# A change to a kernel

A Trainium2 kernel in raw Bass for eight cores. Each change is traced through the code before it is run; then its result is given, and at the end why.

## The inputs

From the reference program:

~~~python
kernel_name = 'mk_prb_d1_jaxref_2048_5a4065'
def setup_inputs(seed: int = 0):
    np.random.seed(seed)
    _w = jnp.asarray
    def _L0_attn_setup():
        import jax, jax.numpy as jnp
        import numpy as np
        NUM_HEADS = 16
        LN_EPS = 1e-05
        def _rope(x):
            S, D = (x.shape[-2], x.shape[-1])
            rot = D // 2
            inv_freq = 1.0 / 10000.0 ** (jnp.arange(0, rot, 2, dtype=jnp.float32) / rot)
            ang = jnp.arange(S, dtype=jnp.float32)[:, None] * inv_freq[None, :]
            ang = jnp.repeat(ang, 2, axis=-1)
            cos, sin = (jnp.cos(ang), jnp.sin(ang))
            xr, xp = (x[..., :rot], x[..., rot:])
            x1, x2 = (xr[..., 0::2], xr[..., 1::2])
            rot_half = jnp.stack((-x2, x1), axis=-1).reshape(xr.shape)
            xr = xr * cos + rot_half * sin
            return jnp.concatenate([xr, xp], axis=-1)
        key = jax.random.key(seed)
        k1, k2, k3 = jax.random.split(key, 3)
        B, S, D = (4, 2048, 2048)
        X = jax.random.normal(k1, (B, S, D), dtype=jnp.float32)
        ln_w = jnp.ones((D,), dtype=jnp.float32)
        ln_b = jnp.zeros((D,), dtype=jnp.float32)
        W_in = jax.random.normal(k2, (D, 3 * D), dtype=jnp.float32) * 0.02
        W_out = jax.random.normal(k3, (D, D), dtype=jnp.float32) * 0.02
        return {'X': X, 'ln_w': ln_w, 'ln_b': ln_b, 'W_in': W_in, 'W_out': W_out}
    _L0_attn_in = _L0_attn_setup()
    def _L0_ffn_setup():
        import jax, jax.numpy as jnp
        import numpy as np
        ZERO_POINT = 128.0
        def _dequant(wq, scale):
            return (wq.astype(jnp.float32) - ZERO_POINT) * scale[:, None]
        key = jax.random.key(seed)
        ks = jax.random.split(key, 7)
        H, I = (2048, 8192)
        B, S = (2, 2048)
        hidden_state = jax.random.normal(ks[0], (B, S, H), dtype=jnp.float32)
        gate_w = jax.random.randint(ks[1], (I, H), 0, 256, dtype=jnp.int32)
        up_w = jax.random.randint(ks[2], (I, H), 0, 256, dtype=jnp.int32)
        down_w = jax.random.randint(ks[3], (H, I), 0, 256, dtype=jnp.int32)
        gate_scale = jax.random.uniform(ks[4], (I,), dtype=jnp.float32) * 0.02
        up_scale = jax.random.uniform(ks[5], (I,), dtype=jnp.float32) * 0.02
        down_scale = jax.random.uniform(ks[6], (H,), dtype=jnp.float32) * 0.02
        return {'hidden_state': hidden_state, 'gate_w': gate_w, 'gate_scale': gate_scale, 'up_w': up_w, 'up_scale': up_scale, 'down_w': down_w, 'down_scale': down_scale}
    _L0_ffn_in = _L0_ffn_setup()
    _d = {
        "L0_attn_X": _L0_attn_in["X"],
        "L0_attn_ln_w": _L0_attn_in["ln_w"],
        "L0_attn_ln_b": _L0_attn_in["ln_b"],
        "L0_attn_W_in": _L0_attn_in["W_in"],
        "L0_attn_W_out": _L0_attn_in["W_out"],
        "L0_ffn_gate_w": _L0_ffn_in["gate_w"],
        "L0_ffn_gate_scale": _L0_ffn_in["gate_scale"],
        "L0_ffn_up_w": _L0_ffn_in["up_w"],
        "L0_ffn_up_scale": _L0_ffn_in["up_scale"],
        "L0_ffn_down_w": _L0_ffn_in["down_w"],
        "L0_ffn_down_scale": _L0_ffn_in["down_scale"],
    }
    _x0 = _d["L0_attn_X"]
    _d["L0_attn_X"] = jax.random.normal(jax.random.fold_in(jax.random.key(seed), 1), (4, 2048, 2048), dtype=_x0.dtype)
    del _x0
    return _d
~~~

## The kernel

This version passes the check below. Parts that the changes do not touch are left out, as marked.

~~~python
import math
from contextlib import ExitStack
import numpy as np
import ml_dtypes
import concourse.bass as bass
import concourse.mybir as mybir
from concourse.bass_utils import run_bass_kernel_spmd
F32 = mybir.dt.float32
BF16 = mybir.dt.bfloat16
F16 = mybir.dt.float16
AF = mybir.ActivationFunctionType
ALU = mybir.AluOpType
# ... lines 13 to 17 left out
NTO = 8
# ... lines 19 to 33 left out
PLACE = [{t: i for i, t in enumerate(ts)} for ts in TILES]
# ... lines 35 to 40 left out
def plan_of(p):
    work = []
    for i, (kind, t) in enumerate(TILES[p]):
# ... lines 44 to 58 left out
LATE = [8, 9] + EARLY + [3, 6] + list(range(10, 32))
# ... lines 60 to 63 left out
class Program:
    def __init__(self, nc, st):
# ... lines 66 to 70 left out
        din("wip", [24, 128, 4096], F32)
        din("wop", [4, 128, 8192], F32)
# ... lines 73 to 89 left out
        def at(name, shape, dtype, offset):
            return nc.alloc_sbuf_tensor_at(name, shape, dtype, offset=offset)
        c = 16512
        self.gsc = at("gsc_sb", [128, NI], F32, c)
        self.usc = at("usc_sb", [128, NI], F32, c + 256)
        self.ones_bb = at("ones_bb", [128, 128], BF16, c + 512)
        self.n128 = at("n128_c", [128, 1], F32, c + 768)
        self.dsc = at("dsc_sb", [128, ND], F32, c + 1792)
        self.rstd = at("rstd_sb", [128, NT], F32, c + 2816)
        self.nmr = at("nmr_sb", [128, NT], F32, c + 2880)
        self.r1p = at("r1p", [128, NT], F32, c + 2944)
        self.eps_c = at("eps_c", [128, 1], F32, c + 3008)
        self.lnw = at("lnw_sb", [128, ND], F32, c + 3072)
        self.lnb = at("lnb_sb", [128, ND], F32, c + 3136)
        self.pm = at("pm_sb", [128, 128], BF16, c + 3200)
        self.idf = at("idf_sb", [128, 128], F32, c + 3456)
        self.ones_f = at("ones_f", [128, 128], F32, c + 3968)
        self.bst = at("bst", [128, 4, 4, 6], F32, c + 4480)
        self.mv = at("mv", [128, NT, 2], F32, c + 4864)
        self.lnv = at("lnv", [128, NT], F32, c + 4992)
        self.rsq = at("rsq", [128, NT], F32, c + 5120)
        self.v1 = at("v1", [128, NT], F32, c + 5184)
        self.ln2 = at("ln2", [128, NT], F32, c + 5248)
        self.r2 = at("r2", [128, NT], F32, c + 5312)
        self.ir2 = at("ir2", [128, NT], F32, c + 5376)
        self.sc = at("sc", [128, NT], F32, c + 5440)
        self.nm = at("nm", [128, NT], F32, c + 5504)
        self.mx = at("mx", [128, 2, 6], F32, c + 5568)
        self.qm = at("qm", [128, 2], F32, c + 5632)
        self.km = at("km", [128, 2], F32, c + 5664)
        self.biasc = [at(f"biasc{i}", [128, 2], F32, c + 5696 + 32 * i) for i in range(2)]
        a = 22272
        self.xn2 = [at(f"xn2_{k}", [128, ND * 512], BF16, a + 16384 * k) for k in range(4)]
        self.cos = at("cos_sb", [128, S], F32, 87808)
        self.sin = at("sin_sb", [128, S], F32, 96000)
        self.k2 = [at(f"k2_{i}", [128, 2 * S], BF16, 104192 + 8192 * i) for i in range(2)]
# ... lines 126 to 132 stand in the diff
        self.rb = at("rb", [128, 512], F32, 206592)
        self.rraw = [at(f"rraw{i}", [128, 512], BF16, 208640 + 1024 * i) for i in range(2)]
        self.ra = [at(f"ra{i}", [128, 512], F32, 210688 + 2048 * i) for i in range(2)]
        self.rs = at("rs", [128, 512], F32, 214784)
        self.sqb = at("sqb", [128, 1024], BF16, 216832)
        self.ctx = [at(f"ctx{i}", [128, 2 * 1024], BF16, 218880 + 4096 * i) for i in range(2)]
        xt_at = [a + 32768, a + 40960, a + 49152, a + 57344, 177920, 186112, 194304, 112384,
                 a + 49152, a + 57344, 177920, 186112, 194304, 112384, 136960, 218880]
        self.xt = [at(f"xt{t}", [128, D], F32, o) for t, o in enumerate(xt_at)]
        self.xnst = [at("xnst0", [128, 8, 512], F16, 136960), at("xnst1", [128, 8, 512], F16, 218880)]
        self.bt = [at(f"bt{i}", [128, 128], F32, 202496 + 512 * i) for i in range(4)]
# ... lines 144 to 151 stand in the diff
        self.wbt = [at(f"wbt{i}", [128, 128], F32, 227072 + 512 * i) for i in range(4)]
        self.raw = [at(f"raw{i}", [128, 4096], F16, o) for i, o in enumerate((55040, 63232, a, a + 8192))]
        self.wsum = [at(f"wsum{i}", [128, 4096], F16, o) for i, o in enumerate((218880, 38656))]
        self.ca = [at(f"ca{i}", [128, 512], F32, 46848 + 2048 * i) for i in range(2)]
        self.cb = [at(f"cb{i}", [128, 512], F32, 50944 + 2048 * i) for i in range(2)]
        self.cc = at("cc", [128, 512], F32, 71424)
        self.hop = at("hop", [128, 7 * 512], BF16, 73472)
        self.h12 = at("h12", [128, 512], BF16, 80640)
        self.xtt = at("xtt", [128, 512], F32, 81664)
        self.hb = [at(f"hb{i}", [128, 7 * 2048], BF16, 153344 + 28672 * i) for i in range(2)]
        self.dw = [at(f"dw{i}", [128, 4096], F16, o) for i, o in enumerate(
            (55040, 63232, a, a + 8192, 38656, 46848, 71424, 79616))]
        self.da = [at(f"da{i}", [128, 512], F32, 210688 + 2048 * i) for i in range(2)]
        self.db = [at(f"db{i}", [128, 512], F32, 214784 + 2048 * i) for i in range(2)]
        self.dd = [at(f"dd{i}", [128, 512], F32, 218880 + 2048 * i) for i in range(2)]
        self.bank = [nc.alloc_psum_tensor(f"bank{i}", [128, 512], F32) for i in range(8)]
        b = self.bank
        self.pj = b[0:2]
        self.pst = b[2:6]
        self.psc = b[2:4]
        self.pcx = b[4:6]
        self.ptu = b[6]
        self.pmi = b[7]
        self.po = b[0:2]
        self.pgu = [b[2:4], b[4:6]]
        self.pdn = [[b[0:2], b[6:8]], [b[2:4], b[4:6]]]
        sem = lambda name: st.enter_context(nc.semaphore(name))
        self.s_const = [sem(f"s_const{i}") for i in range(9)]
        self.s_vconst = sem("s_vconst")
        self.s_ldx = [sem(f"s_ldx{i}") for i in range(16)]
        self.s_bs = sem("s_bs")
        self.s_mv = sem("s_mv")
        self.s_aself = sem("s_aself")
        self.s_vself = sem("s_vself")
        self.s_rs = sem("s_rs")
        self.s_v1 = sem("s_v1")
        self.s_r2 = sem("s_r2")
        self.s_sc = sem("s_sc")
        self.s_xha = sem("s_xha")
        self.s_xhp = sem("s_xhp")
        self.s_bt = sem("s_bt")
        self.s_bT = sem("s_bT")
        self.s_ri = sem("s_ri")
        self.s_tr = sem("s_tr")
# ... lines 196 to 203 stand in the diff
        self.s_ta = sem("s_ta")
        self.s_ts = sem("s_ts")
        self.s_ro = sem("s_ro")
        self.s_sq = sem("s_sq")
        self.s_nm = sem("s_nm")
        self.s_nr = sem("s_nr")
        self.s_bi = sem("s_bi")
        self.s_ms = sem("s_ms")
        self.s_ex = sem("s_ex")
        self.s_av = sem("s_av")
        self.s_sm = sem("s_sm")
        self.s_es = sem("s_es")
        self.s_dn = sem("s_dn")
        self.s_rc = sem("s_rc")
# ... lines 218 to 225 stand in the diff
        self.s_pp = sem("s_pp")
        self.s_poa = sem("s_poa")
        self.s_xl = [sem(f"s_xl{i}") for i in range(4)]
        self.s_r1p = sem("s_r1p")
        self.s_wbt = sem("s_wbt")
        self.s_wT = sem("s_wT")
        self.s_wr = sem("s_wr")
        self.s_xop = sem("s_xop")
        self.s_lr = [sem(f"s_lr{i}") for i in range(4)]
        self.s_gp = {k: sem(f"s_gp{k}") for k in ORDER}
        self.s_gcp = sem("s_gcp")
        self.s_sil = sem("s_sil")
        self.s_fin = sem("s_fin")
        self.s_h12 = sem("s_h12")
        self.s_ws = sem("s_ws")
        self.s_hop = sem("s_hop")
        self.s_hp = sem("s_hp")
        self.s_hst = sem("s_hst")
        self.s_xt = sem("s_xt")
        self.s_xa = sem("s_xa")
        self.s_dl = [sem(f"s_dl{i}") for i in range(8)]
        self.s_hl = [[sem(f"s_hl{i}_{k}") for k in range(7)] for i in range(2)]
        self.s_dc = sem("s_dc")
        self.s_dS = sem("s_dS")
        self.s_dp = {k: sem(f"s_dp{k}") for k in ORDER}
        self.s_dca = sem("s_dca")
        self.s_dcb = sem("s_dcb")
        self.s_dcd = sem("s_dcd")
        self.s_da11 = sem("s_da11")
        self.s_da12 = sem("s_da12")
        self.s_da21 = sem("s_da21")
        self.s_da22 = sem("s_da22")
        self.s_dpa = sem("s_dpa")
        self.s_dpb = sem("s_dpb")
        self.s_dpd = sem("s_dpd")
        self.s_st = sem("s_st")
        self.nv = 0
        self.na = 0
    def tile(self, i):
        return self.acc[:, i * 512:i * 512 + 512]
    def evicted(self, p, tile):
        return 28 * p + PLACE[p][tile] + 1
    def turned(self, p, tile):
        return 6 * p + TURNS[p].index(tile) + 1
    def sync(self, e):
        d = self.d
        self.load_x(e, 0)
        for i, (name, dst) in enumerate([("lnwc", self.lnw), ("lnbc", self.lnb), ("idf", self.idf)]):
# ... lines 274 to 286 stand in the diff
        self.spill_x(e, 0)
        e.wait_ge(self.s_tr, 32)
        for t in (10, 11, 12, 13):
            self.load_x(e, t)
        self.spill_x(e, 1)
        e.wait_ge(self.s_xd[0], 32)
# ... lines 293 to 333 stand in the diff
        e.wait_ge(self.s_po, 32)
        for m in range(2, 4):
            self.load_gu(e, m)
        for j in range(32):
            if j:
                e.wait_ge(self.s_xa, 3 * j)
            e.dma_start(out=self.xtt[:, :], in_=d["xtp"][j // 2, :, j % 2 * 512:j % 2 * 512 + 512]
                        ).then_inc(self.s_xt, 16)
            for m in (2 * j + 4, 2 * j + 5):
                if m < 64:
                    e.wait_ge(self.s_gp[4], m - 3)
                    self.load_gu(e, m)
            if j == 31:
                self.first_down(e)
            e.wait_ge(self.s_hop, 4 * j + 4)
            e.wait_ge(self.s_hp, 3 * j + 3)
            e.dma_start(out=d["hops"][j, :, :, :], in_=self.hop[:, :].rearrange("p (k t) -> p k t", k=7)
                        ).then_inc(self.s_hst, 16)
        e.wait_ge(self.s_gp[4], 64)
        e.wait_ge(self.s_xa, 96)
        for m in range(2, 64):
            if m >= 8:
                e.wait_ge(self.s_dp[4], m - 7)
            if m == 6:
                e.wait_ge(self.s_hst, 16 * 32)
            self.load_dw(e, m)
            part = m % 8 - 2
            if m == 2:
                e.wait_ge(self.s_hst, 16 * 8)
            if m < 8:
                for k in LATER[part]:
                    self.load_h(e, 1, k)
            elif m >= 18 and part >= 0:
                for k in LATER[part]:
                    e.wait_ge(self.s_dp[k], m - part - 10)
                    self.load_h(e, m // 8, k)
        for q in range(8):
            m = 56 + q
            e.wait_ge(self.s_da12, m + 1)
            e.wait_ge(self.s_dpa, m + 1)
            self.store(e, 2 * q)
            e.wait_ge(self.s_da21, m + 1)
            e.wait_ge(self.s_dpd, m + 1)
            self.store(e, 2 * q + 1)
        e.wait_ge(self.s_st, 16 * 16)
    def first_down(self, e):
        for m in range(2):
            self.load_dw(e, m)
        for k in (1, 2, 6, 5):
            e.wait_ge(self.s_gp[k], 64)
        e.wait_ge(self.s_hst, 16 * 4)
        for k in ORDER:
            self.load_h(e, 0, k)
    def load_dw(self, e, m):
        e.dma_start(out=self.dw[m % 8][:, 0:2048], in_=self.d["dwq"][m, :, :]).then_inc(self.s_dl[m % 8], 16)
    def load_h(self, e, r, k):
        e.dma_start(out=self.hb[r % 2][:, XOP[k] * 2048:XOP[k] * 2048 + 2048].rearrange("p (j t) -> p j t", j=4),
                    in_=self.d["hops"][4 * r:4 * r + 4, :, XOP[k], :].rearrange("j p t -> p j t")
                    ).then_inc(self.s_hl[r % 2][XOP[k]], 16)
    def store(self, e, cb):
        e.dma_start(out=self.d["out"][cb * 128:(cb + 1) * 128, :], in_=self.acc[:, cb * 1024:(cb + 1) * 1024]
# ... lines 395 to 407 stand in the diff
            e.dma_start(out=self.d["xns"][:, 8 * q:8 * q + 8, k * 512:(k + 1) * 512], in_=self.xnst[q][:, :, :]
                        ).then_inc(self.s_xd[q], 16)
    def spill_ctx(self, e, h):
        e.wait_ge(self.s_cx, 2 * h + 2)
        e.dma_start(out=self.d["ctxs"][h, :, :], in_=self.ctx[h // 2 % 2][:, (h % 2) * 1024:(h % 2 + 1) * 1024]
# ... lines 413 to 423 stand in the diff
        self.first_tensor(e)
        self.attn_tensor(e)
        self.out_tensor(e)
        self.ffn_tensor(e)
    def first_tensor(self, e):
        e.wait_ge(self.s_const[2], 16)
        e.wait_ge(self.s_vconst, 4)
        for k in range(4):
            if k < 2:
                e.wait_ge(self.s_bt, 4 * k + 4)
                if k:
                    e.wait_ge(self.s_ri, k)
                for i in range(4):
                    m = e.transpose(self.pmi[:, i * 128:(i + 1) * 128], self.bt[i][:, :], self.idf[:, :])
                m.then_inc(self.s_bT, 1)
            if k == 0:
                e.wait_ge(self.s_xha, 4)
            else:
                e.wait_ge(self.s_xhp, 4 * k)
            for c in range(ND):
                n = 16 * k + c
                if n >= 4:
                    e.wait_ge(self.s_te, n - 3)
                    if n - 4 < 32:
                        e.wait_ge(self.s_tn, n - 3)
                for i in range(4):
                    m = e.transpose(self.pst[n % 4][:, i * 128:(i + 1) * 128],
                                    self.xt[4 * k + i][:, c * 128:(c + 1) * 128], self.idf[:, :])
                m.then_inc(self.s_tr, 1)
            for i, (kind, t) in enumerate(TILES[0]):
# ... lines 454 to 460 stand in the diff
                    self.proj_tensor(e, 0, i, c)
                if kind[1:] == "P":
                    self.turn_tensor(e, 0, TURNS[0].index((kind[0] + "R", t)))
                if kind == "V" and t in (8, 9, 10, 11):
                    for j in (2 * (t - 8), 2 * (t - 8) + 1):
                        self.norm_tensor(e, 0, j)
        for j in range(8, 12):
            self.norm_tensor(e, 0, j)
    def proj_tensor(self, e, p, i, c):
        kind, t = TILES[p][i]
        n = 28 * p + i
        if c == 0 and n >= 2:
            e.wait_ge(self.s_ev, n - 1)
        if kind == "V":
            m = e.matmul(self.pj[n % 2][:, 0:256],
                         self.xn2[t // 4][:, c * 512 + (t % 4) * 128:c * 512 + (t % 4) * 128 + 128],
                         self.wbf[2][:, c * 256:c * 256 + 256], start=(c == 0), stop=(c == ND - 1))
        else:
            half = 128 if kind[1] == "P" else 0
            m = e.matmul(self.pj[n % 2][:, :],
                         self.wbf[0 if kind[0] == "Q" else 1][:, c * 256 + half:c * 256 + half + 128],
                         self.xn2[t][:, c * 512:c * 512 + 512], start=(c == 0), stop=(c == ND - 1))
        if c == ND - 1:
            m.then_inc(self.s_pj, 1)
    def turn_tensor(self, e, p, r):
        n = 6 * p + r
        e.wait_ge(self.s_ev, self.evicted(p, TURNS[p][r]))
        if p == 0 and r == 0:
            e.wait_ge(self.s_const[3], 16)
        if n:
            e.wait_ge(self.s_ts, n)
        if p and r == 0:
# ... lines 493 to 499 left out
                e.wait_ge(self.s_nr, j)
            else:
                e.wait_ge(self.s_ri, 2)
        elif NORM_TURN[j]:
            if j == 4:
                e.wait_ge(self.s_ts, 6 * p + 6)
            else:
                e.wait_ge(self.s_nr, 12 * p + (j if j == 11 else j - 1))
        elif j in (0, 5):
            e.wait_ge(self.s_rc, 4 * (p - 1) + (1 if j == 0 else 2))
        else:
            e.wait_ge(self.s_nr, 12 * p + (j if j < 4 else j - 1))
        e.matmul(self.nbank(p, j)[:, :], self.ones_bb[:, :], self.sqb[:, (j % 2) * 512:(j % 2) * 512 + 512],
                 start=True, stop=True).then_inc(self.s_nm, 1)
    def nbank(self, p, j):
        return self.ptu if p and NORM_TURN[j] else self.pmi
    def attn_tensor(self, e):
        for n in range(64 * 8):
            g, s = n // 64, n % 64
            hh, qg, kb = s // 32, s // 16 % 2, s % 16
            if s == 0:
                e.wait_ge(self.s_ro, 6 * g + 6)
                e.wait_ge(self.s_ev, max(self.evicted(g, ("QP", 1)), self.evicted(g, ("KP", 3))))
            if n >= 2:
                e.wait_ge(self.s_ex, n - 1)
            else:
                e.wait_ge(self.s_te, 64)
            e.matmul(self.psc[n % 2][:, :], self.k2[g % 2][:, hh * 2048 + kb * 128:hh * 2048 + (kb + 1) * 128],
                     self.q2[g % 2][:, hh * 1024 + qg * 512:hh * 1024 + qg * 512 + 512],
                     start=True, stop=True).then_inc(self.s_ms, 1)
            if g < 7:
                p = g + 1
                for what in PLAN[p][s]:
# ... lines 533 to 543 stand in the diff
                    else:
                        self.norm_tensor(e, p, what[1])
            else:
                for k, h in FILL[s]:
                    self.early_tensor(e, k, h)
            if n >= 2:
                self.context_tensor(e, n - 2)
            if kb == DEN_STEP[g] and n >= 16:
                self.den_tensor(e, n // 16 - 1)
        self.context_tensor(e, 510)
        self.context_tensor(e, 511)
    def context_tensor(self, e, m):
        g, u, kb = m // 64, m // 16, m % 16
        hh = m % 64 // 32
        e.wait_ge(self.s_ex, m + 1)
        if m % 64 < 16:
            e.wait_ge(self.s_ev, self.evicted(g, ("V", kb)))
        if kb == 0 and u >= 2:
            e.wait_ge(self.s_cx, u - 1)
        e.matmul(self.pcx[u % 2][:, :], self.v2[g % 2][:, kb * 256 + hh * 128:kb * 256 + (hh + 1) * 128],
                 self.ebig[:, kb * 512:kb * 512 + 512], start=(kb == 0), stop=(kb == 15)).then_inc(self.s_av, 1)
    def den_tensor(self, e, u):
        e.wait_ge(self.s_es, u + 1)
        if u:
            e.wait_ge(self.s_rc, u)
        p = u // 4 + 1
        if u == 0:
            e.wait_ge(self.s_nr, 12)
        elif p < 8 and u % 4 in (1, 2):
            e.wait_ge(self.s_nr, 12 * p + (4 if u % 4 == 1 else 10))
        e.matmul(self.pmi[:, :], self.ones_f[:, :], self.es[u % 2][:, :], start=True, stop=True
                 ).then_inc(self.s_dn, 1)
    def early_tensor(self, e, k, h):
        if h == 0:
# ... lines 578 to 584 stand in the diff
        m = e.matmul(self.po[k % 2][:, :], self.wob[0][:, h * 512 + tb // 2 * 128:h * 512 + tb // 2 * 128 + 128],
                     self.ctxf[:, h * 1024 + tb % 2 * 512:h * 1024 + tb % 2 * 512 + 512],
                     start=(h == 0), stop=(h == 13))
# ... lines 588 to 594 stand in the diff
        self.den_tensor(e, 31)
        e.wait_ge(self.s_pp, 6)
        for h in range(14):
            self.outproj(e, 1, h, 0)
        e.wait_ge(self.s_cx, 32)
        for i in (0, 1):
            for h in (14, 15):
# ... lines 602 to 608 stand in the diff
                e.wait_ge(self.s_poa, i - 3)
            else:
                e.wait_ge(self.s_poe, i - 7)
            if 10 <= i < 14:
                self.row_tensor(e, i - 10)
            first = 14 if i < 8 else 0
            for h in range(first, NH):
                self.outproj(e, i, h, first)
    def outproj(self, e, i, h, first):
        fg, tb = LATE[i] // NTO, LATE[i] % NTO
        m = e.matmul(self.po[i % 2][:, :], self.wob[fg % 2][:, h * 512 + tb // 2 * 128:h * 512 + tb // 2 * 128 + 128],
                     self.ctxf[:, h * 1024 + tb % 2 * 512:h * 1024 + tb % 2 * 512 + 512],
                     start=(h == first), stop=(h == NH - 1))
        if h == NH - 1:
            m.then_inc(self.s_po, 1)
    def row_tensor(self, e, q):
        e.wait_ge(self.s_wbt, 4 * q + 4)
        if q:
            e.wait_ge(self.s_wr, q)
        for i in range(4):
            m = e.transpose(self.ptu[:, i * 128:(i + 1) * 128], self.wbt[i][:, :], self.idf[:, :])
        m.then_inc(self.s_wT, 1)
    def ffn_tensor(self, e):
        for j in range(32):
            for k in ORDER:
                for g in range(2):
                    self.gu_tensor(e, j, k, g)
        for m in range(2):
            self.down_tensor(e, m, 1)
        for m in range(2):
            self.down_tensor(e, m, 2)
        for p in range(32):
            x, y, z, w = range(2 * p, 2 * p + 4)
# ... lines 642 to 814 left out
    def attn_vector(self, e):
# ... lines 816 to 835 left out
        for k in range(len(EARLY)):
            e.wait_ge(self.s_po, k + 3)
# ... lines 838 to 858 left out
    def scale_vector(self, e, u):
# ... lines 860 to 866 left out
        if g < 7:
            if g >= 2:
                e.wait_ge(self.s_cd[h % 2], 16 * (g - 1))
# ... lines 870 to 911 left out
            self.inner_vector(e, j)
            if j < 31:
                self.wsum_vector(e, j + 1, 3, 1)
            self.hop_vector(e, j, 0)
            self.final_vector(e, j, 2, 0)
            self.final_vector(e, j, 2, 1)
            self.hop_vector(e, j, 1)
        self.dsum_vector(e, 0)
        self.dsum_vector(e, 1)
        self.down_vector(e, 0, 11)
        self.down_vector(e, 1, 11)
        self.dsum_vector(e, 2)
        self.dsum_vector(e, 3)
        for p in range(32):
            x, y = 2 * p, 2 * p + 1
            self.down_vector(e, x, 22)
            self.down_vector(e, y, 22)
            if p < 30:
                self.dsum_vector(e, x + 4)
                self.dsum_vector(e, y + 4)
            self.down_vector(e, x, 12)
            self.down_vector(e, y, 12)
            if p < 31:
                self.down_vector(e, x + 2, 11)
                self.down_vector(e, y + 2, 11)
            self.down_vector(e, x, 21)
            self.down_vector(e, y, 21)
    def wsum_vector(self, e, j, k, g):
        m, w, s = 2 * j + g, self.raw[(2 * j + g) % 4], self.wsum[g]
        n = 8 * j + {5: 1 + 2 * g, 6: 2 + 2 * g, 7: 5 + g, 3: 7 + g}[k]
        if j:
            e.wait_ge(self.s_gp[k], m - 1)
# ... lines 944 to 950 stand in the diff
        if k == 6:
            e.wait_ge(self.s_ws, n - 1)
            e.tensor_sub(s[:, 1024:2048], s[:, 0:1024], w[:, 0:1024]).then_inc(self.s_ws, 1)
        if k == 7:
            e.tensor_sub(s[:, 2048:3072], w[:, 0:1024], w[:, 2048:3072]).then_inc(self.s_ws, 1)
        if k == 3:
            e.wait_ge(self.s_ws, 8 * j + 2 + 2 * g)
            e.tensor_sub(s[:, 3072:4096], w[:, 1024:2048], s[:, 1024:2048]).then_inc(self.s_ws, 1)
    def final_vector(self, e, j, which, g):
        k = (2, 7, 4)[which]
        e.wait_ge(self.s_gp[k], 2 * j + 1 + g)
        e.wait_ge(self.s_gcp, 6 * j + (1, 5, 3)[which] + g)
        dst, src = (self.cb if which == 2 else self.ca)[g], self.pgu[g][1]
        if g:
            u = self.usc[:, 2 * j + (which > 0):2 * j + (which > 0) + 1]
            e.scalar_tensor_tensor(dst[:, :], src[:, :], u, dst[:, :], ALU.mult, ALU.add).then_inc(self.s_fin, 1)
        else:
            e.tensor_add(dst[:, :], src[:, :], dst[:, :]).then_inc(self.s_fin, 1)
    def inner_vector(self, e, j):
        e.wait_ge(self.s_gp[3], 2 * j + 2)
        e.wait_ge(self.s_sil, 4 * j + 3)
        e.scalar_tensor_tensor(self.h12[:, :], self.pgu[1][0][:, :], self.usc[:, 2 * j:2 * j + 1], self.cc[:, :],
                               ALU.mult, ALU.mult).then_inc(self.s_h12, 1)
    def hop_vector(self, e, j, part):
        def h(k):
            return self.hop[:, XOP[k] * 512:XOP[k] * 512 + 512]
        if part == 0:
            e.wait_ge(self.s_h12, j + 1)
            e.wait_ge(self.s_hp, 3 * j + 2)
            if j:
                e.wait_ge(self.s_hst, 16 * j)
            e.tensor_sub(h(5), self.h12[:, :], h(1)).then_inc(self.s_hop, 1)
# ... lines 983 to 1025 left out
    def first_scalar(self, e):
# ... lines 1027 to 1034 left out
        for k in range(4):
# ... lines 1036 to 1045 left out
            for i, (kind, t) in enumerate(TILES[0]):
# ... lines 1047 to 1122 left out
    def out_scalar(self, e):
        for i in [0, 1] + list(range(8, 32)):
            e.wait_ge(self.s_po, i + 1)
# ... lines 1126 to 1161 left out
    def copy_scalar(self, e, j, which, g):
# ... lines 1163 to 1169 left out
        if j == 0 and which == 0 and g == 0:
            e.wait_ge(self.s_po, 32)
        dst, src = (self.cb if which == 1 else self.ca)[g], self.pgu[g][0]
        if g:
            e.activation(dst[:, :], src[:, :], AF.Copy,
                         scale=self.usc[:, 2 * j + (which > 0):2 * j + (which > 0) + 1]).then_inc(self.s_gcp, 1)
        else:
            e.activation(dst[:, :], src[:, :], AF.Copy).then_inc(self.s_gcp, 1)
    def silu_scalar(self, e, j, which):
        n = 2 * j + which % 2
        if which == 2:
            e.wait_ge(self.s_gp[3], 2 * j + 1)
            if j:
                e.wait_ge(self.s_h12, j)
            e.activation(self.cc[:, :], self.pgu[0][0][:, :], AF.Silu, scale=self.gsc[:, n:n + 1]
                         ).then_inc(self.s_sil, 1)
            return
        e.wait_ge(self.s_fin, 6 * j + {0: 1, 1: 3, 3: 5}[which])
        t = self.cb[0] if which == 3 else self.ca[0]
        e.activation(t[:, :], t[:, :], AF.Silu, scale=self.gsc[:, n:n + 1]).then_inc(self.s_sil, 1)
    def centre_scalar(self, e, m):
        w = self.dw[m % 8][:, 0:2048]
        e.wait_ge(self.s_dl[m % 8], 16 * (m // 8 + 1))
        e.activation(w, w, AF.Identity, bias=self.n128[:, :]).then_inc(self.s_dc, 1)
    def down_scalar(self, e, m, what):
        k, dst, done, freed = {"a": (1, self.da, self.s_dca, self.s_dpa), "b": (6, self.db, self.s_dcb, self.s_dpb),
                               "d": (5, self.dd, self.s_dcd, self.s_dpd)}[what]
        cb = 2 * (m % 8) + (what != "a")
        e.wait_ge(self.s_dp[k], m + 1)
        if m >= 2:
            e.wait_ge(freed, m - 1)
        elif m == 0 and what == "a":
            e.wait_ge(self.s_xa, 96)
# ... lines 1203 to 1241 stand in the diff
        for j in range(32):
            self.inner_pool(e, j, 0)
            self.x_pool(e, j)
            self.inner_pool(e, j, 1)
            self.inner_pool(e, j, 2)
        for m in range(2):
            self.down_pool(e, m, "a")
        for p in range(32):
            x, y = 2 * p, 2 * p + 1
            for what in "bd":
                self.down_pool(e, x, what)
                self.down_pool(e, y, what)
            if p < 31:
                self.down_pool(e, x + 2, "a")
                self.down_pool(e, y + 2, "a")
    def inner_pool(self, e, j, which):
        if j and which == 0:
            e.wait_ge(self.s_hst, 16 * j)
        e.wait_ge(self.s_fin, 6 * j + 2 * which + 2)
        e.wait_ge(self.s_sil, 4 * j + (1, 2, 4)[which])
        k = (1, 3, 2)[which]
        t = self.cb if which == 2 else self.ca
        e.tensor_mul(self.hop[:, XOP[k] * 512:XOP[k] * 512 + 512], t[1][:, :], t[0][:, :]).then_inc(self.s_hp, 1)
    def x_pool(self, e, j):
        th = j % 2 * 512
        e.wait_ge(self.s_xt, 16 * j + 16)
        e.tensor_mul(self.xtt[:, :], self.xtt[:, :], self.rrow[0][:, th:th + 512]).then_inc(self.s_xa, 1)
        e.wait_ge(self.s_xa, 3 * j + 1)
        e.tensor_add(self.xtt[:, :], self.xtt[:, :], self.rrow[1][:, th:th + 512]).then_inc(self.s_xa, 1)
        e.wait_ge(self.s_xa, 3 * j + 2)
        e.tensor_add(self.tile(j), self.tile(j), self.xtt[:, :]).then_inc(self.s_xa, 1)
    def down_pool(self, e, m, what):
        cb, th = 2 * (m % 8) + (what != "a"), what == "d"
        src, ready, done = {"a": (self.da, self.s_dca, self.s_dpa), "b": (self.db, self.s_dcb, self.s_dpb),
                            "d": (self.dd, self.s_dcd, self.s_dpd)}[what]
        e.wait_ge(ready, m + 1)
        if what == "a":
            e.wait_ge(self.s_da11, m + 1)
        if what == "b" and m >= 8:
            e.wait_ge(self.s_da21, m - 7)
        if what == "d":
# ... lines 1283 to 1301 stand in the diff
            e.tensor_scalar(self.xt[t][:, :], self.xt[t][:, :], self.sc[:, t:t + 1], self.nm[:, t:t + 1],
                            ALU.mult, ALU.add).then_inc(self.s_xhp, 1)
    def turn_pool(self, e, p, r):
        kind, t = TURNS[p][r]
        n = 6 * p + r
        e.wait_ge(self.s_ev, self.evicted(p, (kind, t)))
        if n == 0:
            e.wait_ge(self.s_const[4], 16)
        if n >= 2:
            e.wait_ge(self.s_ro, n - 1)
        e.tensor_mul(self.ra[n % 2][:, :], self.rraw[n % 2][:, :], self.cos[:, t * 512:(t + 1) * 512]
                     ).then_inc(self.s_ta, 1)
def build_program():
    nc = bass.Bass("TRN2", target_bir_lowering=False)
    with ExitStack() as st:
        p = Program(nc, st)
        with nc.Block() as blk:
            blk.sync(p.sync)
            blk.tensor(p.tensor)
            blk.vector(p.vector)
            blk.scalar(p.scalar)
            blk.gpsimd(p.gpsimd)
    return nc
def host_prep(inputs):
    X = np.asarray(inputs["L0_attn_X"], dtype=np.float32)
    ln_w = np.asarray(inputs["L0_attn_ln_w"], dtype=np.float32)
    ln_b = np.asarray(inputs["L0_attn_ln_b"], dtype=np.float32)
    W_in = np.ascontiguousarray(np.asarray(inputs["L0_attn_W_in"], dtype=np.float32))
    W_out = np.asarray(inputs["L0_attn_W_out"], dtype=np.float32)
    gw = np.asarray(inputs["L0_ffn_gate_w"])
    uw = np.asarray(inputs["L0_ffn_up_w"])
    dw = np.asarray(inputs["L0_ffn_down_w"])
# ... lines 1334 to 1336 left out
    wip = np.empty((24, 128, 4096), np.float32)
    turned = np.concatenate([np.arange(0, 64), np.arange(128, 192), np.arange(192, 256), np.arange(64, 128)])
    for g in range(8):
        for w, base in enumerate((0, 2048, 4096)):
# ... lines 1341 to 1343 left out
            wip[g * 3 + w] = blk.reshape(16, 128, 256).transpose(1, 0, 2).reshape(128, 4096)
    wop = np.empty((4, 128, 8192), np.float32)
    for fg in range(4):
        blk = W_out[:, fg * 512:(fg + 1) * 512]
        wop[fg] = blk.reshape(16, 128, 512).transpose(1, 0, 2).reshape(128, 8192)
# ... lines 1349 to 1357 left out
    shared = dict(
        wip=wip, wop=wop, guq=guq, dwq=dwq,
# ... lines 1360 to 1398 left out
~~~

## The check

Each version is built for the chip and then run in the instruction-level simulator with its race detector on. The run must end, and the outputs must be finite and agree with the reference within bounds. A version can fail by a data race, a semaphore race, a deadlock, NaN or inf, wrong values, a read of memory that it has not written, or a refusal by the build. The simulator fills memory that was never written with NaN and refuses most reads of bytes that still belong to an earlier tile. The race detector takes semaphore waits and drains, with what follows from them, as order. Queue order serves between TensorE's matmuls and transposes, except in the row-tile case below; on another engine it does not order a compute instruction's write after an earlier compute instruction's read, whatever the distance. It also counts as data races, when nothing orders them, two engines on one PSUM bank and 32-partition quadrant, reads included; two matmuls from different row tiles of one tiling mode into one bank and quadrant; and two Pool instructions in which different Q7 cores both read or both write the same 16 partitions, the cores being counted from each operand's start partition. A wait on an engine's compute instruction covers its earlier compute instructions. Most reads of SBUF or PSUM bytes last written under another tensor's name are refused, padding included.

## Change 1, to the kernel above

~~~diff
--- before.py
+++ after.py
@@ -126,7 +126,6 @@
         self.q2 = [at(f"q2_{i}", [128, 2 * 1024], BF16, 120576 + 4096 * i) for i in range(2)]
         self.v2 = [at(f"v2_{i}", [128, NT * 256], BF16, 128768 + 8192 * i) for i in range(2)]
         self.wbf = [at(f"wbf{i}", [128, 4096], BF16, 145152 + 8192 * i) for i in range(3)]
-        self.wf32 = [at(f"wf32_{i}", [128, 512], F32, 169728 + 2048 * i) for i in range(4)]
         self.ebig = at("ebig", [128, 16 * 512], BF16, 177920)
         self.tsum = at("tsum", [128, 2048], F32, 194304)
         self.es = [at(f"es{i}", [128, 512], F32, 202496 + 2048 * i) for i in range(2)]
@@ -144,8 +143,6 @@
         self.ri = at("ri", [128, 512], F32, 206592)
         self.ctxf = at("ctxf", [128, NH * 1024], BF16, a)
         self.wob = [at(f"wob{i}", [128, 8192], BF16, a + 32768 + 16384 * i) for i in range(2)]
-        self.wof = [[at(f"wof{w}{i}", [128, 512], F32, o + 2048 * i) for i in range(4)]
-                    for w, o in enumerate((208640, 218880))]
         self.acc = at("out_acc", [128, NTO * D], F32, 87808)
         self.xop = [at(f"xop{i}", [128, 4096], F16, 153344 + 8192 * i) for i in range(7)]
         self.rrow = [at(f"rrow{i}", [128, 1024], F32, 210688 + 4096 * i) for i in range(2)]
@@ -196,8 +193,7 @@
         self.s_te = sem("s_te")
         self.s_tn = sem("s_tn")
         self.s_xd = [sem(f"s_xd{i}") for i in range(2)]
-        self.s_wl = [sem(f"s_wl{i}") for i in range(4)]
-        self.s_wc = sem("s_wc")
+        self.s_wd = [sem(f"s_wd{i}") for i in range(3)]
         self.s_pj = sem("s_pj")
         self.s_ev = sem("s_ev")
         self.s_tu = sem("s_tu")
@@ -218,8 +214,7 @@
         self.s_cx = sem("s_cx")
         self.s_cd = [sem(f"s_cd{i}") for i in range(2)]
         self.s_cl = sem("s_cl")
-        self.s_wol = [sem(f"s_wol{i}") for i in range(4)]
-        self.s_woc = sem("s_woc")
+        self.s_wod = [sem(f"s_wod{i}") for i in range(4)]
         self.s_po = sem("s_po")
         self.s_poe = sem("s_poe")
         self.s_pf = sem("s_pf")
@@ -274,13 +269,10 @@
             e.dma_start(out=dst[:, :], in_=d[name][:, :]).then_inc(self.s_const[i], 16)
         for t in (1, 2, 3):
             self.load_x(e, t)
-        self.load_w(e, 0)
         for i, (name, dst) in enumerate([("pmat", self.pm), ("cosp", self.cos), ("sinp", self.sin)]):
             e.dma_start(out=dst[:, :], in_=d[name][:, :]).then_inc(self.s_const[3 + i], 16)
-        self.load_w(e, 1)
         for t in (4, 5, 6, 7):
             self.load_x(e, t)
-        self.load_w(e, 2)
         e.wait_ge(self.s_tr, 16)
         for t in (8, 9):
             self.load_x(e, t)
@@ -293,41 +285,24 @@
         self.load_x(e, 14)
         e.wait_ge(self.s_xd[1], 32)
         self.load_x(e, 15)
-        self.load_w(e, 3)
-        self.load_w(e, 4)
         for i, (name, dst) in enumerate([("gscp", self.gsc), ("uscp", self.usc), ("dscp", self.dsc)]):
             e.dma_start(out=dst[:, :], in_=d[name][:, :]).then_inc(self.s_const[6 + i], 16)
-        for g in range(7):
-            self.load_w(e, 3 * (g + 1) + 2)
-            if g:
-                self.spill_ctx(e, 2 * g - 1)
-            if g < 6:
-                self.load_w(e, 3 * (g + 2))
-            self.spill_ctx(e, 2 * g)
-            if g < 6:
-                self.load_w(e, 3 * (g + 2) + 1)
+        for h in range(13):
+            self.spill_ctx(e, h)
         e.wait_ge(self.s_ro, 6 * 8)
         e.wait_ge(self.s_pj, 28 * 8)
-        for n in range(8):
-            self.load_wo(e, n)
         for q in range(2):
             e.wait_ge(self.s_cd[q], 16 * 6)
         for h in range(12):
             self.load_ctx(e, h)
         self.spill_ctx(e, 13)
-        for n in range(8, 16):
-            self.load_wo(e, n)
         for q in range(2):
             e.wait_ge(self.s_cd[q], 16 * 7)
             self.load_ctx(e, 12 + q)
-        for n in range(16, 32):
-            self.load_wo(e, n)
         e.wait_ge(self.s_cx, 32)
         for i, (slot, half, th) in enumerate(((0, 0, 0), (6, 0, 1), (1, 1, 0), (5, 1, 1))):
             e.dma_start(out=self.xop[slot][:, :].rearrange("p (c t) -> p c t", c=8),
                         in_=d["xns"][:, 8 * half:8 * half + 8, 512 * th:512 * th + 512]).then_inc(self.s_xl[i], 16)
-        for n in range(32, 64):
-            self.load_wo(e, n)
         e.wait_ge(self.s_po, 24)
         for m in range(2):
             self.load_gu(e, m)
@@ -395,13 +370,6 @@
                     ).then_inc(self.s_st, 16)
     def load_x(self, e, t):
         e.dma_start(out=self.xt[t][:, :], in_=self.d["xb"][t * 128:(t + 1) * 128, :]).then_inc(self.s_ldx[t], 16)
-    def load_w(self, e, j):
-        for q in range(8):
-            n = 8 * j + q
-            if n >= 4:
-                e.wait_ge(self.s_wc, n - 3)
-            e.dma_start(out=self.wf32[n % 4][:, :], in_=self.d["wip"][j, :, q * 512:(q + 1) * 512]
-                        ).then_inc(self.s_wl[n % 4], 16)
     def spill_x(self, e, k):
         for q in range(2):
             e.wait_ge(self.s_tn, 16 * k + 8 * q + 8)
@@ -413,11 +381,6 @@
                     ).then_inc(self.s_cd[h % 2], 16)
     def load_ctx(self, e, h):
         e.dma_start(out=self.ctxf[:, h * 1024:(h + 1) * 1024], in_=self.d["ctxs"][h, :, :]).then_inc(self.s_cl, 16)
-    def load_wo(self, e, n):
-        if n >= 4:
-            e.wait_ge(self.s_woc, n - 3)
-        e.dma_start(out=self.wof[n >= 16][n % 4][:, :], in_=self.d["wop"][n // 16, :, (n % 16) * 512:(n % 16 + 1) * 512]
-                    ).then_inc(self.s_wol[n % 4], 16)
     def load_gu(self, e, m):
         e.dma_start(out=self.raw[m % 4][:, :], in_=self.d["guq"][m, :, :]).then_inc(self.s_lr[m % 4], 16)
     def tensor(self, e):
@@ -454,7 +417,7 @@
                 if (t // 4 if kind == "V" else t) != k:
                     continue
                 if i in (0, 2, 4):
-                    e.wait_ge(self.s_wc, 4 * i + 8)
+                    e.wait_ge(self.s_wd[i // 2], 32)
                 if i == 0 or (kind, t) in (("QR", 1), ("KR", 2), ("KR", 3)):
                     e.wait_ge(self.s_te, 16 * k + 16)
                 for c in range(ND):
@@ -533,11 +496,11 @@
                     if what[0] == "mm":
                         i, c = what[1:]
                         if c == 0 and TILES[p][i] == ("QR", 0):
-                            e.wait_ge(self.s_wc, 24 * p + 8)
+                            e.wait_ge(self.s_wd[0], 32 * (p + 1))
                         if c == 0 and TILES[p][i] == ("KR", 0):
-                            e.wait_ge(self.s_wc, 24 * p + 16)
+                            e.wait_ge(self.s_wd[1], 32 * (p + 1))
                         if c == 0 and TILES[p][i] == ("V", 0):
-                            e.wait_ge(self.s_wc, 24 * p + 24)
+                            e.wait_ge(self.s_wd[2], 32 * (p + 1))
                         self.proj_tensor(e, p, i, c)
                     elif what[0] == "turn":
                         self.turn_tensor(e, p, what[1])
@@ -578,7 +541,7 @@
             if k == 0:
                 e.wait_ge(self.s_ev, 28 * 8)
                 e.wait_ge(self.s_cl, 16 * 14)
-                e.wait_ge(self.s_woc, 16)
+                e.wait_ge(self.s_wod[0], 64)
             if k >= 2:
                 e.wait_ge(self.s_pp, k - 1)
         tb = EARLY[k]
@@ -588,7 +551,7 @@
         if h == 13:
             m.then_inc(self.s_pf, 1)
     def out_tensor(self, e):
-        e.wait_ge(self.s_woc, 32)
+        e.wait_ge(self.s_wod[1], 64)
         e.wait_ge(self.s_pp, 5)
         for h in range(14):
             self.outproj(e, 0, h, 0)
@@ -602,7 +565,7 @@
                 self.outproj(e, i, h, 0)
         for i in range(2, 32):
             if i in (16, 24):
-                e.wait_ge(self.s_woc, 2 * i + 16)
+                e.wait_ge(self.s_wod[2 if i == 16 else 3], 64)
             if i < 4:
                 e.wait_ge(self.s_poe, i - 1)
             elif i < 10:
@@ -944,7 +907,7 @@
         elif g and k == 5:
             e.wait_ge(self.s_po, 32)
         elif k == 5:
-            e.wait_ge(self.s_woc, 64)
+            e.wait_ge(self.s_wod[3], 64)
         if k == 5:
             e.wait_ge(self.s_lr[m % 4], 16 * (m // 4 + 1))
             e.tensor_add(s[:, 0:1024], w[:, 2048:3072], w[:, 3072:4096]).then_inc(self.s_ws, 1)
@@ -1203,39 +1166,36 @@
         e.activation(dst[m % 2][:, :], self.pdn[m // 2 % 2][m % 2][0][:, :], AF.Copy,
                      scale=self.dsc[:, cb:cb + 1]).then_inc(done, 1)
     def gpsimd(self, e):
-        self.cast_pool(e, 0)
-        self.cast_pool(e, 1)
+        for j in range(3):
+            self.load_w(e, j)
         self.turn_pool(e, 0, 0)
         self.rows_pool(e, 1)
-        self.cast_pool(e, 2)
         self.turn_pool(e, 0, 1)
         self.turn_pool(e, 0, 2)
         self.turn_pool(e, 0, 3)
         self.rows_pool(e, 2)
-        self.cast_pool(e, 3)
         self.turn_pool(e, 0, 4)
         self.rows_pool(e, 3)
         self.turn_pool(e, 0, 5)
-        self.cast_pool(e, 4)
+        self.load_w(e, 3)
+        self.load_w(e, 4)
         for g in range(7):
             p = g + 1
             for s in range(64):
                 for what in PLAN[p][s]:
                     if what[0] == "turn":
                         self.turn_pool(e, p, what[1])
-                if s < 16 and s % 2:
-                    self.cast_part(e, 3 * p + 2, s // 2)
-                if p < 7 and 16 <= s < 32 and s % 2:
-                    self.cast_part(e, 3 * p + 3, (s - 16) // 2)
-                if p < 7 and 40 <= s < 56 and s % 2:
-                    self.cast_part(e, 3 * p + 4, (s - 40) // 2)
+                if s == 1:
+                    self.load_w(e, 3 * p + 2)
+                if p < 7 and s == 17:
+                    self.load_w(e, 3 * p + 3)
+                if p < 7 and s == 41:
+                    self.load_w(e, 3 * p + 4)
         e.wait_ge(self.s_pj, 28 * 8)
-        for n in range(32):
-            self.cast_out(e, n)
-        for n in range(32, 64):
-            if n % 16 == 0:
-                e.wait_ge(self.s_po, 10 if n == 32 else 16)
-            self.cast_out(e, n)
+        for fg in range(4):
+            if fg >= 2:
+                e.wait_ge(self.s_po, 10 if fg == 2 else 16)
+            self.load_wo(e, fg)
         e.wait_ge(self.s_poe, 26)
         e.wait_ge(self.s_poa, 6)
         e.wait_ge(self.s_wr, 4)
@@ -1283,19 +1243,17 @@
             e.wait_ge(self.s_da22, m + 1)
         a = self.tile(2 * cb + th)
         e.tensor_add(a, a, src[m % 2][:, :]).then_inc(done, 1)
-    def cast_out(self, e, n):
-        e.wait_ge(self.s_wol[n % 4], 16 * (n // 4 + 1))
-        e.tensor_copy(self.wob[n // 16 % 2][:, (n % 16) * 512:(n % 16 + 1) * 512], self.wof[n >= 16][n % 4][:, :]
-                      ).then_inc(self.s_woc, 1)
-    def cast_pool(self, e, j):
-        for q in range(8):
-            self.cast_part(e, j, q)
-    def cast_part(self, e, j, q):
-        p, w, n = j // 3, j % 3, 8 * j + q
-        e.wait_ge(self.s_wl[n % 4], 16 * (n // 4 + 1))
-        if q == 0 and p:
+    def load_wo(self, e, fg):
+        for q in range(4):
+            e.dma_start(out=self.wob[fg % 2][:, q * 2048:q * 2048 + 2048],
+                        in_=self.d["wop"][fg, :, q * 2048:q * 2048 + 2048]).then_inc(self.s_wod[fg], 16)
+    def load_w(self, e, j):
+        p, w = j // 3, j % 3
+        if p:
             e.wait_ge(self.s_pj, self.evicted(p - 1, (("QP", 1), ("KP", 3), ("V", 15))[w]))
-        e.tensor_copy(self.wbf[w][:, q * 512:(q + 1) * 512], self.wf32[n % 4][:, :]).then_inc(self.s_wc, 1)
+        for q in range(2):
+            e.dma_start(out=self.wbf[w][:, q * 2048:q * 2048 + 2048],
+                        in_=self.d["wip"][j, :, q * 2048:q * 2048 + 2048]).then_inc(self.s_wd[w], 16)
     def rows_pool(self, e, k):
         e.wait_ge(self.s_sc, 4 + k)
         for t in range(4 * k, 4 * k + 4):
~~~

### Trace

1. Diff, in order.
   - Removes `wf32` (169728, 8 KiB) and `wof` (208640 and 218880).
   - `s_wl`/`s_wc` become `s_wd[3]`; `s_wol`/`s_woc` become `s_wod[4]`.
   - SP: drops all `load_w`/`load_wo`; the spill loop becomes `for h in range(13)`.
   - TensorE: waits on `s_wc` become `s_wd[w]`, waits on `s_woc` become `s_wod[fg]`.
   - VectorE: `wsum_vector` waits `s_wod[3]` 64 instead of `s_woc` 64.
   - Pool: casts become DMAs straight from fp32 DRAM into bf16 `wbf`/`wob`.

2. Is the new DMA legal? `wip` and `wop` are declared F32, while `wbf` and `wob` are BF16, so these DMAs cast. The Trainium skill's DMA page allows a cast only on DMAs issued from GpSimd. Both loaders are called only in `gpsimd`. Destination and source are each [128, 2048]; a row is contiguous. No engine operand changes.

3. Are the bytes complete? `load_w`: q=0 writes columns 0..2047 and q=1 writes 2048..4095 of 4096. `load_wo`: q=0..3 cover 0..8191 of 8192. The source offsets match, with j in 0..23 and fg in 0..3. All bytes TensorE reads are written under the names `wbf` and `wob`.

4. Semaphore totals. Each `load_w` adds 2×16=32 to `s_wd[j%3]`. For p=0 the wait is 32; for p=1 it is 64; for p=7 it is 256=8×32. The skill warns that two DMAs sharing a semaphore can satisfy an intermediate value early. Here every wait asks for the full sum of both DMAs. Could the next group's load add early? `load_w(3)` first waits `s_pj` for ("QP",1) of p=0, whose matmuls follow TensorE's wait of 32. Middle trip: j=12 (p=4, w=0) waits for QP 1 of p=3, after the wait of 128. Last: j=23 (p=7) waits for V 15 of p=6, after the wait of 224. No increment can stand in for another. `s_wod[fg]` receives 4×16=64 exactly once, and each wait asks for 64.

5. First-pass waits. The old ones were 4i+8: 8, 16, 24 at i=0, 2, 4, cumulative over weights 0, 1, 2. The new ones are `s_wd[0]`, `s_wd[1]`, `s_wd[2]` at 32. The cumulative form also made i=4 cover weight 1. Does separation leave a K tile uncovered? The contents of TILES are left out, but the old value 8 at i=0 covered only weight 0 and the 16 at i=2 only weights 0 and 1, so K cannot start before i=2 nor V before i=4 in the passing code. The per-weight wait at those same positions then covers them, the positions being visited in order. In `attn_tensor` the first QR, KR and V tiles each have their own wait.

6. Overwrite of `wbf` while still read. The old code waited `s_pj` at q=0 of each weight; the new one does so before both DMAs, with the same target tile. The wait sits on the Pool sequencer before the DMA is issued, and `s_pj` is attached to the completed matmul. At p=0 there is no wait: `wbf` spans 145152 to 169728. The neighbours are `xt14`/`xnst0`, 136960 to 145152, and `ebig`/`xt4` from 177920, so nothing earlier lives there.

7. `wob` overwrites. `wob` spans 55040 to 87808, over `xn2[2]`, `xn2[3]` and early `xt` tiles. Pool waits `s_pj` 224, after every projection matmul; `xt` reads precede those on TensorE. For fg=2, `wob[0]` is last read by feature group 0: LATE places 2..9 (EARLY, 3, 6), hence `s_po` 10. For fg=3, group 1 sits at places 0, 1 and 10..15, hence `s_po` 16. TensorE waits `s_wod[2]` at i=16 (tiles 16..23) and `s_wod[3]` at i=24. Closed by those lines.

8. Can Pool's order deadlock? `load_w(3)` now follows turns 4 and 5 of p=0, but its consumer is in `attn_tensor` g=0, after `first_tensor`. In the loop, s==1, 17 and 41 are where the first parts were cast, with the same `s_pj` target. Later parts had no further Pool wait on TensorE, so moving them up adds no circular wait. Pool's `s_po` waits need `wob[0]` and `wob[1]`, issued earlier on the same queue.

9. SP loses waits. Spills: old order 0; 1,2; 3,4; … 11,12 is the same 0..12. `spill_ctx` still waits `s_cx` 2h+2. `load_x(8)` and `load_x(9)` still wait `s_tr` 16, 10..13 wait 32, and 14 and 15 wait `s_xd`. `load_ctx` into 22272..55040 still follows `s_pj` 224. Is `s_cd[0]`>=96 affected, with spill 12 perhaps in flight? The issue order of spills and their waits are unchanged, and the removed waits concerned weights, not spill completion.

10. `xop` loads. Slots 0 and 1 cover `wbf[1]` and `wbf[2]`: their reads and cast DMAs precede `s_pj` 224. Slot 5 covers `tsum`; slot 6 covers `es`, `rb`, `rraw`. SP waits `s_ro` 48 (turns finished) and `s_cx` 32 (all units scaled). The removed `s_woc` waits are not needed for these.

11. A waited cast used to cover earlier Pool compute; a DMA completion need not. Which reads relied on that? `rows_pool` output reaches TensorE through `s_xhp`. Last Pool reads of `cos`, under `acc`: `s_ro` 48 at g=7 follows each turn. TensorE holds that before any `s_pf` or `s_po`, which order the `acc` writers.

12. `wsum[0]` at 218880 overlaps `ctx`. Formerly `s_woc` 64 also came after SP's wait for spill 13, through `wof`. Does `s_wod[3]` keep it? SP waits `s_cd` 112, issues `load_ctx(12)` and `load_ctx(13)` to reach `s_cl` 224, which `early_tensor` waits. `s_po` 16 follows, Pool waits it before `load_wo(3)`, and VectorE then waits `s_wod[3]`. The chain holds. `raw[0]` and `raw[1]` over `wob[0]` still follow `s_po` 24.

13. Semaphores drop by ten and gain seven; SBUF shrinks. Descriptor load is modest: 128 long rows per DMA, 8 partitions per engine. No fault found. The riskiest new access is the cast DMA into `wob[0]` for fg=2, closed by `s_po` 10 before issue and `s_wod[2]` 64 before reading. The residual doubt lies in left-out lines. The forecast is that the version passes.

Verdict before the run: it passes the check (chance of passing: 85 in 100).

### Result

The version failed with a semaphore race.

~~~text
SemaphoreRace: DVE (I-15903) waits for semaphore $165 s_cd0 >= 16, which can be met by SP (I-211) (incremented it to 16) and also by SP (I-215) (incremented it to 32): on hardware the wait may pass after either.
~~~

## Trying a fix

The message sets the DVE wait `e.wait_ge(self.s_cd[h % 2], 16 * (g - 1))` against two spills. At g=2, h=4 it asks `s_cd0` >= 16, meaning spill 0 (I-211). Spill 2 (I-215) adds the next 16 and waits only for `s_cx` 6, so it can be in flight beside spill 0, before DVE's wait; partial increments of both can make up 16. Formerly weight loads with `s_wc` waits stood between the spills and likely ordered them through Pool; the change's `for h in range(13)` leaves none. Each spill needs the completed count of its predecessor on the same semaphore, 16 * (h // 2). Placing the wait in `spill_ctx` covers both parities, later g, SP's own wait for 96, and spill 13. `s_wd` and `s_wod` waits take full sums and need nothing.

~~~diff
--- before.py
+++ after.py
@@ -377,4 +377,6 @@
                         ).then_inc(self.s_xd[q], 16)
     def spill_ctx(self, e, h):
+        if h >= 2:
+            e.wait_ge(self.s_cd[h % 2], 16 * (h // 2))
         e.wait_ge(self.s_cx, 2 * h + 2)
         e.dma_start(out=self.d["ctxs"][h, :, :], in_=self.ctx[h // 2 % 2][:, (h % 2) * 1024:(h % 2 + 1) * 1024]
~~~

Every increment of `s_cd[0]` and `s_cd[1]` now follows all earlier ones, so each DVE count names exactly its spills. Spill 12 waits for 96 from spills 0 to 10, and spill 13 for 96 from 1 to 11. SP waits only for DMAs it has already issued, so no deadlock arises, and no space changes. The remaining risk is a second order that the removed weight waits supplied in left-out lines; the printed chains show none, so passing is likely. Chance of passing: 83 in 100.

The patched version passed the check.

The pass shows that the check finds no second fault behind this race; the patched version was not run on a chip. The patch cures the fault: spill h+2 is issued only when spill h has landed, which gives up their overlap. For h=13 the added wait is redundant, since SP has already waited for `s_cd[1]` at 96. One semaphore per `ctx` slot and half, four in all, would be another mend, with SP's own waits adjusted.

## Why change 1 failed

An intermediate count on a semaphore shared by two DMAs in flight does not say which of them landed; the DMA page of the Trainium skill warns of this. Before the change, `load_w` 8, between the two spills, waited `s_wc` 61, thus for loads issued after the first. The version before the change passed, so the check took that wait as covering the spill. A chip is exposed, though the four units of `s_cx` between the spills should make it rare (not run).

The trace in hindsight. Step 9 went wrong: "the removed waits concerned weights, not spill completion." It assumed that a wait named for weights ordered only weights. The pairs left unordered ran up to spills 10 and 12; spill 13 still followed SP's own wait for `s_cd[1]` at 96. Step 13's "No fault found" falls with this.

Step 4 cited the skill's warning about a shared semaphore but applied it only to `s_wd` and `s_wod`. The same question put to the printed `.then_inc(self.s_cd[h % 2], 16)` and VectorE's `16 * (g - 1)` shows the race. Step 9 even asked about spill 12 and `s_cd[0]` at 96, then closed the question on unchanged issue order, which is not completion order.

To carry over. When a change removes loads and their waits from a queue that also issues other DMAs, recheck every semaphore those remaining DMAs share: an intermediate count needs the earlier DMA's completion ordered before the next one is issued, unless the next one is ordered after the wait itself.
